# A change to a kernel

A Trainium2 kernel in raw Bass. Each change is traced through the code before it is run; then its result is given, and at the end why.

## The inputs

From the reference program:

~~~python
kernel_name = 'mk_early_fusion_d1_tok_img1024_r4_3ef7e2'
~~~

The reference program's inputs, by name, type and shape:

~~~text
x: float32 [4, 1, 512, 256]
txt: float32 [4, 32, 256]
L0_tok_w_qkv: float32 [768, 256]
L0_tok_b_qkv: float32 [768]
L0_tok_w_out: float32 [256, 256]
L0_tok_b_out: float32 [256]
L0_attn_W1: float32 [256, 768]
L0_attn_b1: float32 [768]
L0_attn_W2: float32 [256, 256]
L0_attn_b2: float32 [256]
L0_ffn_router_weight: float32 [32, 256]
L0_ffn_e_score_correction_bias: float32 [32]
L0_ffn_gate_up_proj: float32 [32, 256, 256]
L0_ffn_down_proj: float32 [32, 256, 128]
L0_ffn_shared_gate: float32 [512, 256]
L0_ffn_shared_up: float32 [512, 256]
L0_ffn_shared_down: float32 [256, 512]
~~~

## The kernel

This version passes the check below. Parts that the changes do not touch are left out, as marked.

~~~python
from contextlib import ExitStack
import concourse.bass as bass
from concourse import mybir
ALU = mybir.AluOpType
ACT = mybir.ActivationFunctionType
AX = mybir.AxisListType
F32 = mybir.dt.float32
BF16 = mybir.dt.bfloat16
I32 = mybir.dt.int32
U32 = mybir.dt.uint32
P = 128
NB, S_IMG, S_TXT, D = 4, 512, 32, 256
S_ALL = S_IMG + S_TXT
T_ALL = NB * S_ALL
NT = T_ALL // P
HEADS, HD = 16, 16
GROUPS, GH = 4, 4
KC = D // P
PARTS = 3
STACK = 6 * HD
E, TOPK, INTER, SHARED, CAP = 32, 8, 128, 512, 512
LIMIT, ROUTE_SCALE, LN_EPS = 7.0, 2.5, 1e-5
CT = CAP // P
SCALE = HD ** -0.5
class Turns:
    def __init__(self, banks, segments):
        self.place, self.per = {}, {}
        before = [0] * banks
        for segment, names in segments:
            count = [0] * banks
            for i, name in enumerate(names):
                bank = i % banks
                count[bank] += 1
                self.place[segment, name] = (bank, before[bank] + count[bank])
            self.per[segment] = count
            times = NB - 2 if segment == "middle" else 1
            before = [x + times * y for x, y in zip(before, count)]
    def of(self, segment, b, name):
        bank, n = self.place[segment, name]
        if segment == "middle":
            return bank, (b * self.per[segment][bank]) + (n - self.per[segment][bank])
        return bank, n
def attention_layer(nc, tag, causal, xT, w_qk, b_qk, w_v, b_v, w_o, b_o, consts, qk_dram, residual, txt, y_dram,
                    ynT_dram, yn_dram=None, router=None, odds_dram=None):
    S = S_ALL if causal else S_IMG
    TAIL = S - S_IMG
    KT = S_IMG // P
    VT = KT + (1 if causal else 0)
    R = STACK + 2
    G = GROUPS
    ORDER = (0, 2, 1, 3)
# ... lines 52 to 61 left out
    MU, SU = len(max_units), len(score_units)
    units_of = [[u for u, (j, _) in enumerate(score_units) if j == jj] for jj in range(KT)]
    NPROB = sum(len(us) for us in units_of)
    v_pairs = [(t, min(t + 2, VT)) for t in range(0, VT, 2)]
    def score_steps(g):
        out, at = [], 0
        for j in range(KT):
            ahead = min(SU, units_of[j][-1] + 3)
            out += [("s", g, u) for u in range(at, ahead)] + [("av", g, j)]
            at = max(at, ahead)
        out += [("s", g, u) for u in range(at, SU)]
        return out + ([("ot", g)] if TAIL else [])
    def output_steps():
        c = [("ct", i) for i in range(len(v_pairs))]
        p = [("cp", i) for i in range(len(v_pairs))]
        return [c[0], c[1], p[0]] + ([c[2], p[1], p[2]] if len(c) > 2 else [p[1]])
    def norm_steps():
        return [x for i in range(len(v_pairs)) for x in (("nm", i), ("nx", i))] + \
            ([("lg",)] if router is not None else []) + [("store_norm",)]
    def project_steps():
        return ([("qt",)] if TAIL else []) + [("qk", m) for m in range(4)]
    def turned(db, g):
        return [("on", db, g)] + ([("nt", db, g)] if TAIL else [])
    def body_steps(first, last):
        out = []
        for k in range(G):
# ... lines 88 to 91 left out
            def put(lo, hi, steps):
                at.extend((lo + (hi - lo) * (i + 0.5) / len(steps), x) for i, x in enumerate(steps))
# ... lines 94 to 121 left out
    MISC_KINDS = ("tr", "ot", "on", "nt", "qt", "qk", "v", "ct", "cp", "nx", "lg", "text")
# ... lines 123 to 125 left out
    with ctx:
        def sb(name, shape, dt):
            return ctx.enter_context(nc.sbuf_tensor(f"{tag}_{name}", shape, dt))
        def ps(name, shape, dt):
            return ctx.enter_context(nc.psum_tensor(f"{tag}_{name}", shape, dt))
        def sem(name):
            return ctx.enter_context(nc.semaphore(f"{tag}_{name}"))
# ... lines 133 to 181 left out
        s_const = sem("constants_loaded")
# ... lines 183 to 206 left out
        s_out = sem("rows_stored")
# ... lines 208 to 219 left out
        YN = 16 * (1 + (4 if yn_dram is not None else 0))
        CONSTS = 16 * (9 + (1 if router is not None else 0))
        MROW = 16 * (4 if TAIL else 2)
        NP_ = len(v_pairs)
# ... lines 224 to 234 left out
        def width(j):
            return S_IMG - (P * j if causal else 0)
# ... lines 237 to 607 left out
        def _(pool):
            pool.memset(v_ones[:], 1.0).then_inc(s_preset, 1)
            pool.memset(eps[:], LN_EPS).then_inc(s_set, 1)
            pool.memset(minus_half[:], -0.5).then_inc(s_set, 1)
            pool.sem_inc(s_yn_out, YN)
            for q in (*s_exp, s_o_read, *s_ms_read, s_base):
                pool.sem_inc(q, 1)
            pool.sem_inc(s_mx_free, 2)
            pool.sem_inc(s_av_done, KT)
            for q in (*s_mrow, s_out):
                pool.sem_inc(q, 16)
            pool.wait_ge(s_const, CONSTS)
            pool.wait_ge(s_set, 2)
            def handle(segment, b, x):
                if x[0] in ("cp", "text"):
                    lo, hi = v_pairs[x[1]] if x[0] == "cp" else (0, 1)
                    if x[0] == "cp":
                        pool.wait_ge(s_mv, (b - 1) * VT + (hi + YN0))
                    else:
                        pool.wait_ge(s_mv, 1)
                    nc.gpsimd.tensor_tensor(shifted[:, lo:hi], mean_var[:, lo:hi, 1], eps[:, 0:hi - lo], ALU.add
                                            ).then_inc(s_shift, 1)
                    if x[0] == "cp":
                        pool.wait_ge(s_shift, (b - 1) * NP_ + (x[1] + 1 + YN0))
                    else:
                        pool.wait_ge(s_shift, 1)
                    nc.gpsimd.tensor_tensor(rstd[:, lo:hi], shifted[:, lo:hi], minus_half[:, 0:hi - lo], ALU.pow
                                            ).then_inc(s_rstd, 1)
                elif x[0] == "qk":
                    step = x[1]
                    m = ORDER[step]
                    pool.wait_ge(s_high, b * 4 + (step + 5))
                    nc.gpsimd.tensor_tensor(qk_rest[:, m, :], qk_full[:, m, :], qk_part[:, m, 0, :],
                                            ALU.subtract).then_inc(s_rest, 1)
                    for ss in ((step - 1,) if step < 3 else (2, 3)):
                        if ss >= 0:
                            mm = ORDER[ss]
                            pool.wait_ge(s_mid, b * 4 + (ss + 5))
                            nc.gpsimd.tensor_tensor(qk_part[:, mm, 2, :], qk_rest[:, mm, :], qk_part[:, mm, 1, :],
                                                    ALU.subtract).then_inc(s_low, 1)
                elif x[0] == "load_res":
                    pool.wait_ge(s_out, (b - 1) * (16 * NP_) + 16)
                    pool.wait_ge(s_res, b * 32)
                    nc.gpsimd.tensor_tensor(base[:, 0:KT, :], res[:, 0:KT, :],
                                            bo[:, None, :].to_broadcast([P, KT, D]), ALU.add)
                    nc.gpsimd.tensor_tensor(base[0:TAIL, KT, :], res[0:TAIL, KT, :], bo[0:TAIL, :],
                                            ALU.add).then_inc(s_base, 1)
            run(pool, handle)
        @block.vector
        def _(dve):
# ... lines 658 to 663 left out
            def statistics(lo, hi, before):
                for t in range(lo, hi):
                    nc.vector.bn_stats(stats[:, t, :], y_rows[:, t, :]).then_inc(s_stats, 1)
                dve.wait_ge(s_stats, before + (hi - lo))
                dve.sem_inc(s_dve, 1)
                for t in range(lo, hi):
                    nc.vector.bn_aggr(mean_var[:, t, :], stats[:, t, :]).then_inc(s_mv, 1)
            def normalize(lo, hi):
                for t in range(lo, hi):
                    nc.vector.tensor_scalar(yn[:, t, :], y_rows[:, t, :], mean_var[:, t, 0:1], rstd[:, t:t + 1],
                                            ALU.subtract, ALU.mult).then_inc(s_yn, 1)
            def handle(segment, b, x):
# ... lines 676 to 679 left out
                if kind == "mx":
# ... lines 681 to 694 left out
                    if u == MU - 1:
# ... lines 696 to 698 left out
                        if TAIL:
                            nc.vector.tensor_tensor(neg_max_t[:, g % 2, 2:3], neg_max_t[:, g % 2, 0:1],
                                                    neg_max_t[:, g % 2, 1:2], ALU.min).then_inc(s_negt, 1)
                            dve.wait_ge(s_negt, b * G + (db * G + g + 1))
                            nc.vector.tensor_copy(max_part_t[:, g % 2, 0:1], neg_max_t[:, g % 2, 2:3]
# ... lines 704 to 710 left out
                elif kind in ("on", "nt"):
# ... lines 712 to 719 left out
                    nc.vector.tensor_tensor(
                        o_rows[r, lo:hi, 64 * g:64 * g + 64].rearrange("p t (h d) -> p t h d", h=GH), o[:, :, :, 0:HD],
                        o_inv[r, g, lo:hi, :, None].to_broadcast([r.stop, hi - lo, GH, HD]), ALU.mult).then_inc(read, 1)
                elif kind == "v":
                    lo, hi = v_pairs[x[1]]
# ... lines 725 to 733 left out
                elif kind == "cp":
                    lo, hi = v_pairs[x[1]]
                    dve.wait_ge(s_ms_ready[bank], n)
                    if lo == 0:
                        dve.wait_ge(s_out, (b - 1) * (16 * NP_) + 16)
                        if residual is not None:
                            dve.wait_ge(s_base, b + 1)
# ... lines 741 to 785 left out
def experts_layer(nc, h_dram, xnT_dram, xn_dram, odds_dram, slots_dram, w, out):
    ctx = ExitStack()
    with ctx:
        def sb(name, shape, dt, where=ctx):
            return where.enter_context(nc.sbuf_tensor(f"e_{name}", shape, dt))
        def sem(name):
            return ctx.enter_context(nc.semaphore(f"e_{name}"))
        idf = sb("ident", [P, P], F32)
        step_rows = sb("step_rows", [P, E + 1, 2, CT], F32)
        with ExitStack() as early:
            def se(name, shape, dt):
                return sb(name, shape, dt, early)
            h = se("h", [P, NT, D], F32)
            xT = se("xT", [P, KC, T_ALL], F32)
            bias = se("bias", [P, E], F32)
            before = se("before", [P, P], BF16)
            ones = se("ones", [P, P], BF16)
            iota_bf = se("iota_bf", [P, 32], BF16)
            token = se("token", [P, 1], F32)
            spare = se("spare", [P, E * CT], F32)
# ... lines 806 to 817 left out
            lo = se("lo", [P, NT, E], BF16)
            one_hi = se("one_hi", [P, NT, E, 32], BF16)
            lo_token = se("lo_token", [P, NT, E, 2, 16], BF16)
            parts = se("parts", [P, 8, 4, 2, 16], F32)
            table = se("table", [P, 8, 16], F32)
            rows = se("rows", [P, P], F32)
            s_gu = se("s_gu", [P, KC, 2 * SHARED], F32)
            s_down = se("s_down", [P, SHARED // P, D], F32)
            s_silu = se("s_silu", [P, 2, 512], F32)
            s_up = se("s_up", [P, 2, 512], F32)
            s_rows = se("s_rows", [P, 2, D], F32)
            s_h = se("s_h", [P, 2, SHARED // P, 512], F32)
            bank = [early.enter_context(nc.psum_tensor(f"e_t{i}", [P, 512], F32)) for i in range(4)]
            yb = [early.enter_context(nc.psum_tensor(f"e_y{i}", [P, 512], F32)) for i in range(2)]
            pr = early.enter_context(nc.psum_tensor("e_pr", [P, 512], F32))
            pt = early.enter_context(nc.psum_tensor("e_pt", [P, 512], F32))
            (s_in, s_x, s_x_rest, s_xn_out, s_const, s_shared, s_down_in, s_odds, s_v, s_chosen, s_pos, s_onehot, s_lo, s_tile, s_table, s_table_read, s_rows_out, s_rows_in,
             s_rows_turned, s_tab, s_gain, s_sgu, s_silu_done, s_hid, s_y, s_y_read, s_added, s_out, s_zero) = [
                sem(n) for n in (
                    "h_loaded", "xT_loaded", "xT_rest_loaded", "gains_stored", "router_constants", "shared_weights", "shared_down_loaded", "odds_loaded",
                    "vector_steps", "chosen_ready", "pos_ready", "onehot_ready", "low_onehot_ready",
                    "tile_numbers_ready", "table_ready", "table_read", "table_stored", "table_loaded",
                    "table_turned", "table_rows_ready", "gains_ready", "shared_gate_up", "shared_silu",
                    "shared_hidden", "shared_y", "shared_y_read", "shared_y_added", "rows_stored", "step_rows_zeroed")]
            block = early.enter_context(nc.Block())
            F = SHARED // P
            chunks = [(512 * c, min(512, T_ALL - 512 * c)) for c in range(-(-T_ALL // 512))]
            chunk_of = [range(lo // P, (lo + wd) // P) for lo, wd in chunks]
            @block.sync
            def _(sp):
                sp.dma_start(scores[:], odds_dram.rearrange("(n p) e -> p n e", p=P)).then_inc(s_odds, 16)
                sp.dma_start(bias[:], w["e_bias"]).then_inc(s_odds, 16)
                features = xnT_dram.rearrange("(c p) t -> p c t", p=P)
                sp.dma_start(s_gu[:], w["s_gu"]).then_inc(s_shared, 16)
                sp.dma_start(xT[:, :, 0:512], features[:, :, 0:512]).then_inc(s_x, 16)
                for dst, src in ((idf, w["ident_f"]), (before, w["before"]), (ones, w["ones_bf"]),
                                 (iota_bf, w["iota_bf"]), (token, w["token"]), (spare, w["spare"])):
                    sp.dma_start(dst[:], src).then_inc(s_const, 16)
                sp.dma_start(xT[:, :, 512:], features[:, :, 512:]).then_inc(s_x_rest, 16)
                sp.dma_start(s_down[:], w["s_down"]).then_inc(s_down_in, 16)
                rows_of = h_dram.rearrange("(n p) d -> p n d", p=P)
                sp.dma_start(h[:], rows_of).then_inc(s_in, 16)
                sp.wait_ge(s_in, 16)
                sp.dma_start(out[T_ALL:T_ALL + CAP, :].rearrange("(n p) d -> p n d", p=P), h[:, 0:CT]
                             ).then_inc(s_out, 16)
                by_row = xn_dram.rearrange("(n p) d -> p n d", p=P)
                sp.wait_ge(s_gain, 1)
                sp.dma_start(by_row[:, :, D:D + E], gain[:]).then_inc(s_xn_out, 16)
                out_rows = out[0:T_ALL, :].rearrange("(n p) d -> p n d", p=P)
                for c in range(3):
                    sp.wait_ge(s_added, 2 + chunk_of[c].stop)
                    sp.dma_start(out_rows[:, chunk_of[c].start:chunk_of[c].stop],
                                 h[:, chunk_of[c].start:chunk_of[c].stop]).then_inc(s_out, 16)
                sp.wait_ge(s_tab, 4)
                sp.dma_start(slots_dram.rearrange("(g p l) -> p g l", p=P, l=16), table[:]).then_inc(s_rows_out, 16)
                sp.wait_ge(s_rows_out, 16)
                sp.dma_start(rows[:], slots_dram.rearrange("(r s) -> r s", s=P)).then_inc(s_rows_in, 16)
                sp.wait_ge(s_added, 2 + NT)
                sp.dma_start(out_rows[:, chunk_of[3].start:NT], h[:, chunk_of[3].start:NT]).then_inc(s_out, 16)
                sp.wait_ge(s_xn_out, 16)
                sp.wait_ge(s_out, 16 * 5)
            @block.gpsimd
            def _(pool):
                pool.sem_inc(s_hid, 2)
                pool.sem_inc(s_y_read, 2)
                pool.sem_inc(s_added, 2)
                pool.wait_ge(s_out, 16)
                def hidden(c):
                    wd = chunks[c][1]
                    for f in range(F):
                        n = F * c + f
                        if f == 1 and c > 0:
                            add(c - 1)
                        pool.wait_ge(s_silu_done, n + 1)
                        nc.gpsimd.tensor_tensor(s_h[:, c % 2, f, 0:wd], s_silu[:, n % 2, 0:wd],
                                                s_up[:, n % 2, 0:wd], ALU.mult).then_inc(s_hid, 1)
                def add(c):
                    for t in chunk_of[c]:
                        pool.wait_ge(s_y_read, t + 3)
                        nc.gpsimd.tensor_tensor(h[:, t, :], h[:, t, :], s_rows[:, t % 2], ALU.add
                                                ).then_inc(s_added, 1)
                for c in range(len(chunks)):
                    hidden(c)
                add(len(chunks) - 1)
            @block.scalar
            def _(act):
                def silu(c):
                    wd = chunks[c][1]
                    for f in range(F):
                        n = F * c + f
                        act.wait_ge(s_sgu, n + 1)
                        act.wait_ge(s_hid, n + 1)
                        nc.scalar.activation(s_silu[:, n % 2, 0:wd], bank[2 * (n % 2)][:, 0:wd], ACT.Silu)
                        nc.scalar.copy(s_up[:, n % 2, 0:wd], bank[2 * (n % 2) + 1][:, 0:wd]).then_inc(s_silu_done, 1)
                        if f == 0 and c > 0:
                            results(c - 1)
                def results(c):
                    for t in chunk_of[c]:
                        act.wait_ge(s_y, t + 1)
                        act.wait_ge(s_added, t + 1)
                        nc.scalar.copy(s_rows[:, t % 2], yb[t % 2][:, 0:D]).then_inc(s_y_read, 1)
                silu(0)
                silu(1)
                act.wait_ge(s_lo, 1)
                for t in range(NT):
                    i = nc.scalar.activation(lo_token[:, t, :, 1, :], lo_token[:, t, :, 0, :], ACT.Copy, scale=float(t))
                i.then_inc(s_tile, 1)
                for c in range(2, len(chunks)):
                    silu(c)
                results(len(chunks) - 1)
            @block.tensor
            def _(pe):
                pe.wait_ge(s_x, 16)
                def gate_up(c):
                    at, wd = chunks[c]
                    for f in range(F):
                        n = F * c + f
                        pe.wait_ge(s_hid, n + 1)
                        for half in range(2):
                            for ch in range(KC):
                                mm = pe.matmul(bank[2 * (n % 2) + half][:, 0:wd],
                                               s_gu[:, ch, SHARED * half + P * f:SHARED * half + P * f + P],
                                               xT[:, ch, at:at + wd], start=(ch == 0), stop=(ch == KC - 1))
                        mm.then_inc(s_sgu, 1)
                        if f == 0 and c > 0:
                            down(c - 1)
                def down(c):
                    if c == 0:
                        pe.wait_ge(s_down_in, 16)
                    pe.wait_ge(s_hid, F * (c + 1) + 2)
                    for t in chunk_of[c]:
                        pe.wait_ge(s_y_read, t + 1)
                        o = P * t - chunks[c][0]
                        for f in range(F):
                            mm = pe.matmul(yb[t % 2][:, 0:D], s_h[:, c % 2, f, o:o + P], s_down[:, f, :],
                                           start=(f == 0), stop=(f == F - 1))
                        mm.then_inc(s_y, 1)
                pe.wait_ge(s_shared, 16)
                gate_up(0)
                pe.wait_ge(s_chosen, 1)
                pe.wait_ge(s_const, 16 * 6)
                pe.matmul(pt[:, 0:E], before[:, :], chosen_bf[:, 0, :], start=True, stop=True)
                pe.matmul(pr[:, :], before[:, :], chosen_bf[:, 1:NT, :].rearrange("p t e -> p (t e)"), start=True,
                          stop=False)
                for t in reversed(range(NT - 1)):
                    mm = pe.matmul(pr[:, E * t:].rearrange("p (t e) -> p t e", e=E), ones[:, :],
                                   chosen_bf[:, t, None, :].to_broadcast([P, NT - 1 - t, E]), start=False,
                                   stop=(t == 0), skip_group_check=(t > 0))
                mm.then_inc(s_pos, 1)
                pe.wait_ge(s_x_rest, 16)
                gate_up(1)
                gate_up(2)
                for part in range(2):
                    pe.wait_ge(s_onehot, 1) if part == 0 else pe.wait_ge(s_table_read, 1)
                    for g in range(4 * part, 4 * part + 4):
                        for t in range(NT):
                            mm = pe.matmul(pt[:, P * (g % 4):P * (g % 4) + P],
                                           one_hi[:, t, 4 * g:4 * g + 4, :].rearrange("p e a -> p (e a)"),
                                           lo_token[:, t, 4 * g:4 * g + 4, :, :].rearrange("p e k b -> p (e k b)"),
                                           start=(t == 0), stop=(t == NT - 1))
                    mm.then_inc(s_table, 1)
                gate_up(3)
                gate_up(4)
                down(4)
                pe.wait_ge(s_rows_in, 16)
                pe.transpose(bank[0][:, 0:P], rows[:, :], idf[:, :]).then_inc(s_rows_turned, 1)
            @block.vector
            def _(dve):
                nc.vector.memset(step_rows[:], 0.0).then_inc(s_zero, 1)
                steps = [0]
                def then(i):
                    steps[0] += 1
                    i.then_inc(s_v, 1)
                    dve.wait_ge(s_v, steps[0])
                v = nc.vector
                dve.wait_ge(s_odds, 32)
                then(v.tensor_scalar(scores[:], scores[:], 1.0, None, ALU.add))
                then(v.reciprocal(scores[:], scores[:]))
# ... lines 996 to 1001 left out
                then(i)
                v.tensor_tensor(chosen_bf[:], struck[:], ranked[:], ALU.not_equal).then_inc(s_chosen, 1)
                then(v.tensor_tensor(left[:], struck[:], ranked[:], ALU.is_equal))
                dve.wait_ge(s_chosen, 1)
                then(v.tensor_tensor(gain[:], scores[:], chosen_bf[:], ALU.mult))
                then(v.tensor_reduce(total[:], gain[:], AX.X, ALU.add))
# ... lines 1008 to 1010 left out
                v.tensor_tensor(gain[:], gain[:], total[:, :, None].to_broadcast([P, NT, E]), ALU.mult
                                ).then_inc(s_gain, 1)
                dve.wait_ge(s_const, 16 * 6)
                dve.wait_ge(s_pos, 1)
                v.scalar_tensor_tensor(pos_i[:, 0, :], left[:, 0, :], 4096.0, pt[:, 0:E], ALU.mult, ALU.add)
                then(v.scalar_tensor_tensor(pos_i[:, 1:NT, :], left[:, 1:NT, :], 4096.0,
# ... lines 1017 to 1021 left out
                v.tensor_tensor(lo_token[:, :, :, 0, :], lo[:, :, :, None].to_broadcast([P, NT, E, 16]),
                                iota_bf[:, None, None, 0:16].to_broadcast([P, NT, E, 16]), ALU.is_equal
                                ).then_inc(s_lo, 1)
                v.tensor_tensor(one_hi[:], hi[:, :, :, None].to_broadcast([P, NT, E, 32]),
                                iota_bf[:, None, None, :].to_broadcast([P, NT, E, 32]), ALU.is_equal)
                dve.wait_ge(s_tile, 1)
                v.tensor_scalar(lo_token[:, :, :, 0, :], lo_token[:, :, :, 0, :], token[:, 0:1], None, ALU.mult
                                ).then_inc(s_onehot, 1)
                for part in range(2):
                    dve.wait_ge(s_table, part + 1)
                    then(v.tensor_copy(parts[:, 4 * part:4 * part + 4],
                                       pt[:, :].rearrange("p (g e k b) -> p g e k b", g=4, e=4, k=2)))
                    dve.sem_inc(s_table_read, 1)
                for e in range(4):
                    r = slice(32 * e, 32 * e + 32)
                    v.scalar_tensor_tensor(table[r], parts[r, :, e, 1, :], float(P), parts[r, :, e, 0, :], ALU.mult,
                                           ALU.add).then_inc(s_tab, 1)
                dve.wait_ge(s_rows_turned, 1)
                dve.wait_ge(s_zero, 1)
                of_slot = bank[0][:, 0:P]
                by_expert = of_slot.rearrange("p (n c) -> p n c", c=CT)
# ... lines 1043 to 1048 left out
        ROW = D + E
        gate_up = sb("gate_up", [P, 2, KC, 2 * INTER], F32)
        down = sb("down", [P, 2, D], F32)
# ... lines 1052 to 1054 left out
        xgT = sb("xgT", [P, 2, KC, CAP], F32)
        g_lim = sb("g_lim", [P, 2, CAP], F32)
        u_lim = sb("u_lim", [P, 2, CAP], F32)
        silu = sb("silu", [P, 2, CAP], F32)
        hid = sb("hid", [P, 2, CAP], F32)
        y = sb("y", [P, 2, CT, D], F32)
        tp = ctx.enter_context(nc.psum_tensor("e_tp", [P, KC, 512], F32))
        gu = [ctx.enter_context(nc.psum_tensor(f"e_gu{i}", [P, 2, 512], F32)) for i in range(2)]
        yp = ctx.enter_context(nc.psum_tensor("e_yp", [P, 2, 512], F32))
        q_w = [sem(f"gate_up{k}_loaded") for k in range(2)]
        q_wd = [sem(f"down{k}_loaded") for k in range(2)]
        q_g = [sem(f"rows{k}_gathered") for k in range(2)]
        q_sc = sem("results_added")
        (q_now, q_pool, q_turned, q_xT, q_gain, q_gu, q_gl, q_ul, q_silu, q_hid, q_y, q_yr) = [
            sem(n) for n in ("step_rows_ready", "pool_waited", "rows_turned", "xT_taken",
                             "gains_taken", "gate_up_ready",
                             "gate_limited", "up_limited", "silu_ready", "hidden_ready", "y_ready", "y_weighed")]
        block = ctx.enter_context(nc.Block())
        HALF = E // 2
        @block.sync
        def _(sp):
            def load_gate_up(n, k):
                sp.dma_start(gate_up[:, k], w["gate_up"][bass.ds(n, 1)].rearrange("e p c o -> p (e c) o")
                             ).then_inc(q_w[k], 16)
            def load_down(n, k):
                sp.dma_start(down[:, k], w["down"][bass.ds(n, 1)].rearrange("e p o -> p (e o)")
                             ).then_inc(q_wd[k], 16)
            for k in range(2):
                load_gate_up(k, k)
                load_down(k, k)
            sp.wait_ge(q_gu, 2)
            load_gate_up(2, 0)
            with sp.Fori(0, HALF - 2) as i:
                sp.wait_ge(q_gu, 4 * i + 4)
                load_gate_up(2 * i + 3, 1)
                sp.wait_ge(q_y, 2 * i + 1)
                load_down(2 * i + 2, 0)
                sp.wait_ge(q_gu, 4 * i + 6)
                load_gate_up(2 * i + 4, 0)
                sp.wait_ge(q_y, 2 * i + 2)
                load_down(2 * i + 3, 1)
            sp.wait_ge(q_gu, 2 * (E - 2))
            load_gate_up(E - 1, 1)
            sp.wait_ge(q_y, E - 3)
            load_down(E - 2, 0)
            sp.wait_ge(q_y, E - 2)
            load_down(E - 1, 1)
        @block.gpsimd
        def _(pool):
            pool.sem_inc(q_xT, 1)
            pool.sem_inc(q_ul, 2)
            pool.sem_inc(q_yr, 1)
            def gather(k):
                for c in range(CT):
                    pool.indirect_dma_start(xg[:, k, c, :], None, xn_dram,
                                            bass.IndirectOffsetOnAxis(now[:, k, 0, c:c + 1], 0)
                                            ).then_inc(q_g[k], 16)
            def add(k):
                for c in range(CT):
                    pool.indirect_dma_start(out, bass.IndirectOffsetOnAxis(now[:, k, 1, c:c + 1], 0),
                                            y[:, 1 - k, c, :], None, compute_op=ALU.add).then_inc(q_sc, 16)
            def ready():
                pool.sem_inc(q_pool, 1)
            for k in range(2):
                pool.wait_ge(q_now, k + 1)
                gather(k)
            def step(i, k, rows=True, results=True, first=False):
                n = 2 * i + k
                pool.wait_ge(q_now, n + 3)
                if rows:
                    pool.wait_ge(q_gain, n + 1)
                    pool.wait_ge(q_turned, n + 1)
                    ready()
                    gather(k)
                if results:
                    pool.wait_ge(q_yr, n + 1)
                    if not first:
                        pool.wait_ge(q_sc, (16 * CT) * n - 16 * CT)
                    ready()
                    add(k)
            step(0, 0, results=False)
            step(0, 1, first=True)
            with pool.Fori(1, HALF - 1) as i:
                for k in range(2):
                    step(i, k)
            for k in range(2):
                step(HALF - 1, k, rows=False)
            step(HALF, 0, rows=False)
            pool.wait_ge(q_sc, 16 * CT * E)
        @block.tensor
        def _(pe):
            def turn(n, i, k):
                pe.wait_ge(q_g[k], 16 * CT * (i + 1))
                pe.wait_ge(q_xT, 2 * n + 1)
                for ch in range(KC):
                    for c in range(CT):
                        mm = pe.transpose(tp[:, ch, P * c:P * c + P], xg[:, k, c, P * ch:P * ch + P], idf[:, :])
                mm.then_inc(q_turned, 1)
            def compute(n, i, k):
                pe.wait_ge(q_w[k], 16 * (i + 1))
                pe.wait_ge(q_xT, 2 * n + 3)
                pe.wait_ge(q_ul, n + 1)
                for half in range(2):
                    for ch in range(KC):
                        mm = pe.matmul(gu[k][:, half, :], gate_up[:, k, ch, INTER * half:INTER * half + INTER],
                                       xgT[:, k, ch, :], start=(ch == 0), stop=(ch == KC - 1))
                    mm.then_inc(q_gu, 1)
            def finish(n, i, k):
                pe.wait_ge(q_wd[k], 16 * (i + 1))
                pe.wait_ge(q_hid, n + 1)
                pe.wait_ge(q_yr, n + 1)
                for c in range(CT):
                    mm = pe.matmul(yp[:, c // 2, D * (c % 2):D * (c % 2) + D], hid[:, k, P * c:P * c + P], down[:, k, :],
                                   start=True, stop=True)
                mm.then_inc(q_y, 1)
            turn(0, 0, 0)
            compute(0, 0, 0)
            turn(1, 0, 1)
            with pe.Fori(0, HALF - 1) as i:
                n = 2 * i
                compute(n + 1, i, 1)
                turn(n + 2, i + 1, 0)
                finish(n, i, 0)
                compute(n + 2, i + 1, 0)
                turn(n + 3, i + 1, 1)
                finish(n + 1, i, 1)
            compute(E - 1, HALF - 1, 1)
            finish(E - 2, HALF - 1, 0)
            finish(E - 1, HALF - 1, 1)
        @block.scalar
        def _(act):
            def take(n, k):
                act.wait_ge(q_turned, n + 1)
                for ch in range(KC):
                    nc.scalar.copy(xgT[:, k, ch, :], tp[:, ch, :]).then_inc(q_xT, 1)
            def gate(n, k):
                act.wait_ge(q_gl, n + 1)
                nc.scalar.activation(silu[:, k, :], g_lim[:, k, :], ACT.Silu).then_inc(q_silu, 1)
            def result(n, k, first=False):
                act.wait_ge(q_y, n + 1)
                act.wait_ge(q_gain, n + 1)
                if not first:
                    act.wait_ge(q_sc, (16 * CT) * n - 16 * CT)
                for c in range(CT):
                    a = nc.scalar.activation(y[:, k, c, :], yp[:, c // 2, D * (c % 2):D * (c % 2) + D], ACT.Copy,
                                             scale=gains[:, k, c:c + 1])
                a.then_inc(q_yr, 1)
            take(0, 0)
            gate(0, 0)
            take(1, 1)
            for k in range(2):
                gate(k + 1, 1 - k)
                take(k + 2, k)
                result(k, k, first=True)
            with act.Fori(1, HALF - 1) as i:
                for k in range(2):
                    gate(2 * i + (k + 1), 1 - k)
                    take(2 * i + (k + 2), k)
                    result(2 * i + k, k)
            gate(E - 1, 1)
            result(E - 2, 0)
            result(E - 1, 1)
        @block.vector
        def _(dve):
            v = nc.vector
            def stage(m, k, added=True):
                if added:
                    dve.wait_ge(q_sc, (16 * CT) * m - 2 * (16 * CT))
                v.tensor_scalar(now[:, k], step_rows[:, bass.ds(m, 1)].rearrange("p m a c -> p (m a) c"), 1.0, None,
                                ALU.mult).then_inc(q_now, 1)
            def take_gains(n, i, k):
                dve.wait_ge(q_g[k], 16 * CT * (i + 1))
                dve.wait_ge(q_yr, n)
                v.tensor_scalar(gains[:, k, :], xg[:, k, :, bass.ds(n + D, 1)].rearrange("p c g -> p (c g)"), 1.0,
                                None, ALU.mult).then_inc(q_gain, 1)
            def limit(n, k):
                dve.wait_ge(q_gu, 2 * n + 1)
                v.tensor_scalar(g_lim[:, k, :], gu[k][:, 0, :], LIMIT, None, ALU.min).then_inc(q_gl, 1)
                dve.wait_ge(q_gu, 2 * n + 2)
                v.tensor_scalar(u_lim[:, k, :], gu[k][:, 1, :], LIMIT, -LIMIT, ALU.min, ALU.max).then_inc(q_ul, 1)
            def hidden(n, k):
                dve.wait_ge(q_ul, n + 3)
                dve.wait_ge(q_silu, n + 1)
                v.tensor_tensor(hid[:, k, :], silu[:, k, :], u_lim[:, k, :], ALU.mult).then_inc(q_hid, 1)
            for k in range(2):
                v.tensor_scalar(now[:, k, 0, :], step_rows[:, E - 2 + k, 0, :], 1.0, None, ALU.mult
                                ).then_inc(q_now, 1)
            for k in range(2):
                dve.wait_ge(q_g[k], 16 * CT)
                v.tensor_scalar(gains[:, k, :], xg[:, k, :, D + k], 1.0, None, ALU.mult).then_inc(q_gain, 1)
                if k == 0:
                    stage(0, 0, added=False)
            limit(0, 0)
            hidden(0, 0)
            def step(i, k, added=True):
                n = 2 * i + k
                limit(n + 1, 1 - k)
                stage(n + 1, 1 - k, added)
                hidden(n + 1, 1 - k)
                take_gains(n + 2, i + 1, k)
            for k in range(2):
                step(0, k, added=False)
            with dve.Fori(1, HALF - 1) as i:
                for k in range(2):
                    step(i, k)
            limit(E - 1, 1)
            stage(E - 1, 1)
            hidden(E - 1, 1)
            stage(E, 0)
def expert_inputs(router_weight, e_bias, gate_up, down, shared_gate, shared_up, shared_down):
    import numpy as np
    return {
# ... lines 1267 to 1285 left out
ATTENTION = ("wqk", "bqk", "wv", "bv", "wo", "bo")
def early_fusion(nc, a, out):
    def scratch(name, shape, dt):
        return nc.dram_tensor(name, shape, dt, kind="Internal").ap()
# ... lines 1290 to 1303 left out
def kernel(x, txt, L0_tok_w_qkv, L0_tok_b_qkv, L0_tok_w_out, L0_tok_b_out, L0_attn_W1, L0_attn_b1, L0_attn_W2,
# ... lines 1305 to 1322 left out
    aps = {k: nc.dram_tensor("in_" + k, v.shape, mybir.dt.from_np(v.dtype), kind="ExternalInput").ap()
           for k, v in arrays.items()}
    out = nc.dram_tensor("out", [T_ALL + CAP, D], F32, kind="ExternalOutput").ap()
# ... lines 1326 to 1329 left out
~~~

## The check

Each version is built for the chip and then run in the instruction-level simulator with its race detector on. The run must end, and the outputs must be finite and agree with the reference within bounds. A version can fail by a data race, a semaphore race, a deadlock, NaN or inf, wrong values, a read of memory that it has not written, or a refusal by the build. The simulator fills memory that was never written with NaN and refuses most reads of bytes that still belong to an earlier tile.

## Change 1, to the kernel above

~~~diff
--- before.py
+++ after.py
@@ -21,6 +21,7 @@
 E, TOPK, INTER, SHARED, CAP = 32, 8, 128, 512, 512
 LIMIT, ROUTE_SCALE, LN_EPS = 7.0, 2.5, 1e-5
 CT = CAP // P
+LATER = 12
 SCALE = HD ** -0.5
 class Turns:
     def __init__(self, banks, segments):
@@ -792,11 +793,14 @@
             return ctx.enter_context(nc.semaphore(f"e_{name}"))
         idf = sb("ident", [P, P], F32)
         step_rows = sb("step_rows", [P, E + 1, 2, CT], F32)
+        xT = sb("xT", [P, KC, T_ALL], F32)
+        s_gu = sb("s_gu", [P, KC, 2 * SHARED], F32)
+        s_down = sb("s_down", [P, SHARED // P, D], F32)
+        FIRST = NT - LATER
         with ExitStack() as early:
             def se(name, shape, dt):
                 return sb(name, shape, dt, early)
             h = se("h", [P, NT, D], F32)
-            xT = se("xT", [P, KC, T_ALL], F32)
             bias = se("bias", [P, E], F32)
             before = se("before", [P, P], BF16)
             ones = se("ones", [P, P], BF16)
@@ -821,8 +825,6 @@
             parts = se("parts", [P, 8, 4, 2, 16], F32)
             table = se("table", [P, 8, 16], F32)
             rows = se("rows", [P, P], F32)
-            s_gu = se("s_gu", [P, KC, 2 * SHARED], F32)
-            s_down = se("s_down", [P, SHARED // P, D], F32)
             s_silu = se("s_silu", [P, 2, 512], F32)
             s_up = se("s_up", [P, 2, 512], F32)
             s_rows = se("s_rows", [P, 2, D], F32)
@@ -831,17 +833,17 @@
             yb = [early.enter_context(nc.psum_tensor(f"e_y{i}", [P, 512], F32)) for i in range(2)]
             pr = early.enter_context(nc.psum_tensor("e_pr", [P, 512], F32))
             pt = early.enter_context(nc.psum_tensor("e_pt", [P, 512], F32))
-            (s_in, s_x, s_x_rest, s_xn_out, s_const, s_shared, s_down_in, s_odds, s_v, s_chosen, s_pos, s_onehot, s_lo, s_tile, s_table, s_table_read, s_rows_out, s_rows_in,
-             s_rows_turned, s_tab, s_gain, s_sgu, s_silu_done, s_hid, s_y, s_y_read, s_added, s_out, s_zero) = [
+            (s_in, s_x, s_xn_out, s_const, s_shared, s_down_in, s_odds, s_v, s_chosen, s_pos, s_onehot, s_lo, s_tile, s_table, s_table_read, s_rows_out, s_rows_in,
+             s_rows_turned, s_tab, s_gain, s_sgu, s_silu_done, s_hid, s_y, s_y_read, s_added, s_past, s_out, s_zero) = [
                 sem(n) for n in (
-                    "h_loaded", "xT_loaded", "xT_rest_loaded", "gains_stored", "router_constants", "shared_weights", "shared_down_loaded", "odds_loaded",
+                    "h_loaded", "xT_loaded", "gains_stored", "router_constants", "shared_weights", "shared_down_loaded", "odds_loaded",
                     "vector_steps", "chosen_ready", "pos_ready", "onehot_ready", "low_onehot_ready",
                     "tile_numbers_ready", "table_ready", "table_read", "table_stored", "table_loaded",
                     "table_turned", "table_rows_ready", "gains_ready", "shared_gate_up", "shared_silu",
-                    "shared_hidden", "shared_y", "shared_y_read", "shared_y_added", "rows_stored", "step_rows_zeroed")]
+                    "shared_hidden", "shared_y", "shared_y_read", "shared_y_added", "rows_past_tokens_stored", "rows_stored", "step_rows_zeroed")]
             block = early.enter_context(nc.Block())
             F = SHARED // P
-            chunks = [(512 * c, min(512, T_ALL - 512 * c)) for c in range(-(-T_ALL // 512))]
+            chunks = [(512 * c, min(512, FIRST * P - 512 * c)) for c in range(-(-FIRST * P // 512))]
             chunk_of = [range(lo // P, (lo + wd) // P) for lo, wd in chunks]
             @block.sync
             def _(sp):
@@ -849,22 +851,23 @@
                 sp.dma_start(bias[:], w["e_bias"]).then_inc(s_odds, 16)
                 features = xnT_dram.rearrange("(c p) t -> p c t", p=P)
                 sp.dma_start(s_gu[:], w["s_gu"]).then_inc(s_shared, 16)
-                sp.dma_start(xT[:, :, 0:512], features[:, :, 0:512]).then_inc(s_x, 16)
+                sp.dma_start(xT[:, :, 0:FIRST * P], features[:, :, 0:FIRST * P]).then_inc(s_x, 16)
                 for dst, src in ((idf, w["ident_f"]), (before, w["before"]), (ones, w["ones_bf"]),
                                  (iota_bf, w["iota_bf"]), (token, w["token"]), (spare, w["spare"])):
                     sp.dma_start(dst[:], src).then_inc(s_const, 16)
-                sp.dma_start(xT[:, :, 512:], features[:, :, 512:]).then_inc(s_x_rest, 16)
+                sp.dma_start(xT[:, :, FIRST * P:], features[:, :, FIRST * P:]).then_inc(s_x, 16)
                 sp.dma_start(s_down[:], w["s_down"]).then_inc(s_down_in, 16)
                 rows_of = h_dram.rearrange("(n p) d -> p n d", p=P)
                 sp.dma_start(h[:], rows_of).then_inc(s_in, 16)
                 sp.wait_ge(s_in, 16)
                 sp.dma_start(out[T_ALL:T_ALL + CAP, :].rearrange("(n p) d -> p n d", p=P), h[:, 0:CT]
-                             ).then_inc(s_out, 16)
+                             ).then_inc(s_past, 16)
                 by_row = xn_dram.rearrange("(n p) d -> p n d", p=P)
                 sp.wait_ge(s_gain, 1)
                 sp.dma_start(by_row[:, :, D:D + E], gain[:]).then_inc(s_xn_out, 16)
                 out_rows = out[0:T_ALL, :].rearrange("(n p) d -> p n d", p=P)
-                for c in range(3):
+                sp.dma_start(out_rows[:, FIRST:NT], h[:, FIRST:NT]).then_inc(s_out, 16)
+                for c in range(len(chunks)):
                     sp.wait_ge(s_added, 2 + chunk_of[c].stop)
                     sp.dma_start(out_rows[:, chunk_of[c].start:chunk_of[c].stop],
                                  h[:, chunk_of[c].start:chunk_of[c].stop]).then_inc(s_out, 16)
@@ -872,16 +875,15 @@
                 sp.dma_start(slots_dram.rearrange("(g p l) -> p g l", p=P, l=16), table[:]).then_inc(s_rows_out, 16)
                 sp.wait_ge(s_rows_out, 16)
                 sp.dma_start(rows[:], slots_dram.rearrange("(r s) -> r s", s=P)).then_inc(s_rows_in, 16)
-                sp.wait_ge(s_added, 2 + NT)
-                sp.dma_start(out_rows[:, chunk_of[3].start:NT], h[:, chunk_of[3].start:NT]).then_inc(s_out, 16)
                 sp.wait_ge(s_xn_out, 16)
-                sp.wait_ge(s_out, 16 * 5)
+                sp.wait_ge(s_x, 32)
+                sp.wait_ge(s_out, 16 * (1 + len(chunks)))
             @block.gpsimd
             def _(pool):
                 pool.sem_inc(s_hid, 2)
                 pool.sem_inc(s_y_read, 2)
                 pool.sem_inc(s_added, 2)
-                pool.wait_ge(s_out, 16)
+                pool.wait_ge(s_past, 16)
                 def hidden(c):
                     wd = chunks[c][1]
                     for f in range(F):
@@ -916,18 +918,15 @@
                         act.wait_ge(s_y, t + 1)
                         act.wait_ge(s_added, t + 1)
                         nc.scalar.copy(s_rows[:, t % 2], yb[t % 2][:, 0:D]).then_inc(s_y_read, 1)
-                silu(0)
-                silu(1)
+                for c in range(len(chunks)):
+                    silu(c)
+                results(len(chunks) - 1)
                 act.wait_ge(s_lo, 1)
                 for t in range(NT):
                     i = nc.scalar.activation(lo_token[:, t, :, 1, :], lo_token[:, t, :, 0, :], ACT.Copy, scale=float(t))
                 i.then_inc(s_tile, 1)
-                for c in range(2, len(chunks)):
-                    silu(c)
-                results(len(chunks) - 1)
             @block.tensor
             def _(pe):
-                pe.wait_ge(s_x, 16)
                 def gate_up(c):
                     at, wd = chunks[c]
                     for f in range(F):
@@ -952,8 +951,6 @@
                             mm = pe.matmul(yb[t % 2][:, 0:D], s_h[:, c % 2, f, o:o + P], s_down[:, f, :],
                                            start=(f == 0), stop=(f == F - 1))
                         mm.then_inc(s_y, 1)
-                pe.wait_ge(s_shared, 16)
-                gate_up(0)
                 pe.wait_ge(s_chosen, 1)
                 pe.wait_ge(s_const, 16 * 6)
                 pe.matmul(pt[:, 0:E], before[:, :], chosen_bf[:, 0, :], start=True, stop=True)
@@ -964,9 +961,11 @@
                                    chosen_bf[:, t, None, :].to_broadcast([P, NT - 1 - t, E]), start=False,
                                    stop=(t == 0), skip_group_check=(t > 0))
                 mm.then_inc(s_pos, 1)
-                pe.wait_ge(s_x_rest, 16)
-                gate_up(1)
-                gate_up(2)
+                pe.wait_ge(s_shared, 16)
+                pe.wait_ge(s_x, 32)
+                for c in range(len(chunks)):
+                    gate_up(c)
+                down(len(chunks) - 1)
                 for part in range(2):
                     pe.wait_ge(s_onehot, 1) if part == 0 else pe.wait_ge(s_table_read, 1)
                     for g in range(4 * part, 4 * part + 4):
@@ -976,9 +975,6 @@
                                            lo_token[:, t, 4 * g:4 * g + 4, :, :].rearrange("p e k b -> p (e k b)"),
                                            start=(t == 0), stop=(t == NT - 1))
                     mm.then_inc(s_table, 1)
-                gate_up(3)
-                gate_up(4)
-                down(4)
                 pe.wait_ge(s_rows_in, 16)
                 pe.transpose(bank[0][:, 0:P], rows[:, :], idf[:, :]).then_inc(s_rows_turned, 1)
             @block.vector
@@ -1058,6 +1054,9 @@
         silu = sb("silu", [P, 2, CAP], F32)
         hid = sb("hid", [P, 2, CAP], F32)
         y = sb("y", [P, 2, CT, D], F32)
+        s_silu = sb("s_silu2", [P, 512], F32)
+        s_h = sb("s_h2", [P, SHARED], F32)
+        s_rows = sb("s_rows2", [P, D], F32)
         tp = ctx.enter_context(nc.psum_tensor("e_tp", [P, KC, 512], F32))
         gu = [ctx.enter_context(nc.psum_tensor(f"e_gu{i}", [P, 2, 512], F32)) for i in range(2)]
         yp = ctx.enter_context(nc.psum_tensor("e_yp", [P, 2, 512], F32))
@@ -1065,6 +1064,9 @@
         q_wd = [sem(f"down{k}_loaded") for k in range(2)]
         q_g = [sem(f"rows{k}_gathered") for k in range(2)]
         q_sc = sem("results_added")
+        (q_sgu, q_ssilu, q_shid, q_sy, q_srows, q_sadd) = [
+            sem(n) for n in ("later_shared_gate_up", "later_shared_silu", "later_shared_hidden", "later_shared_y",
+                             "later_shared_rows", "later_shared_added")]
         (q_now, q_pool, q_turned, q_xT, q_gain, q_gu, q_gl, q_ul, q_silu, q_hid, q_y, q_yr) = [
             sem(n) for n in ("step_rows_ready", "pool_waited", "rows_turned", "xT_taken",
                              "gains_taken", "gate_up_ready",
@@ -1104,8 +1106,9 @@
             pool.sem_inc(q_xT, 1)
             pool.sem_inc(q_ul, 2)
             pool.sem_inc(q_yr, 1)
-            def gather(k):
-                for c in range(CT):
+            pool.sem_inc(q_srows, 1)
+            def gather(k, cs=range(CT)):
+                for c in cs:
                     pool.indirect_dma_start(xg[:, k, c, :], None, xn_dram,
                                             bass.IndirectOffsetOnAxis(now[:, k, 0, c:c + 1], 0)
                                             ).then_inc(q_g[k], 16)
@@ -1118,14 +1121,26 @@
             for k in range(2):
                 pool.wait_ge(q_now, k + 1)
                 gather(k)
-            def step(i, k, rows=True, results=True, first=False):
+            def add_shared(i):
+                pool.wait_ge(q_sc, (16 * CT) * (2 * i + 1))
+                pool.wait_ge(q_srows, i + 2)
+                ready()
+                pool.dma_start(out[bass.ds(i * P + FIRST * P, P), :], s_rows[:, :], accum_op=ALU.add
+                               ).then_inc(q_sadd, 16)
+            def step(i, k, rows=True, results=True, first=False, shared=False):
                 n = 2 * i + k
                 pool.wait_ge(q_now, n + 3)
                 if rows:
                     pool.wait_ge(q_gain, n + 1)
                     pool.wait_ge(q_turned, n + 1)
                     ready()
-                    gather(k)
+                    if shared:
+                        gather(k, range(CT // 2))
+                        add_shared(i - 1)
+                        gather(k, range(CT // 2, CT))
+                        pool.wait_ge(q_sadd, 16 * i)
+                    else:
+                        gather(k)
                 if results:
                     pool.wait_ge(q_yr, n + 1)
                     if not first:
@@ -1134,7 +1149,10 @@
                     add(k)
             step(0, 0, results=False)
             step(0, 1, first=True)
-            with pool.Fori(1, HALF - 1) as i:
+            with pool.Fori(1, LATER + 1) as i:
+                for k in range(2):
+                    step(i, k, shared=(k == 0))
+            with pool.Fori(LATER + 1, HALF - 1) as i:
                 for k in range(2):
                     step(i, k)
             for k in range(2):
@@ -1170,14 +1188,42 @@
             turn(0, 0, 0)
             compute(0, 0, 0)
             turn(1, 0, 1)
-            with pe.Fori(0, HALF - 1) as i:
+            def shared_gate_up(i):
+                pe.wait_ge(q_ul, 2 * i + 4)
+                for half in range(2):
+                    for f in range(SHARED // P):
+                        for ch in range(KC):
+                            mm = pe.matmul(gu[1][:, half, P * f:P * f + P],
+                                           s_gu[:, ch, SHARED * half + P * f:SHARED * half + P * f + P],
+                                           xT[:, ch, bass.ds(i * P + FIRST * P, P)], start=(ch == 0),
+                                           stop=(ch == KC - 1))
+                mm.then_inc(q_sgu, 1)
+            def shared_down(i):
+                pe.wait_ge(q_xT, 4 * i + 9)
+                pe.wait_ge(q_shid, i + 1)
+                for f in range(SHARED // P):
+                    mm = pe.matmul(tp[:, 0, 0:D], s_h[:, P * f:P * f + P], s_down[:, f, :], start=(f == 0),
+                                   stop=(f == SHARED // P - 1))
+                mm.then_inc(q_sy, 1)
+            def two_steps(i, shared):
                 n = 2 * i
                 compute(n + 1, i, 1)
+                if shared:
+                    pe.wait_ge(q_srows, i + 1)
                 turn(n + 2, i + 1, 0)
                 finish(n, i, 0)
                 compute(n + 2, i + 1, 0)
+                if shared:
+                    shared_gate_up(i)
                 turn(n + 3, i + 1, 1)
                 finish(n + 1, i, 1)
+                if shared:
+                    shared_down(i)
+            with pe.Fori(0, LATER) as i:
+                two_steps(i, True)
+            pe.wait_ge(q_srows, LATER + 1)
+            with pe.Fori(LATER, HALF - 1) as i:
+                two_steps(i, False)
             compute(E - 1, HALF - 1, 1)
             finish(E - 2, HALF - 1, 0)
             finish(E - 1, HALF - 1, 1)
@@ -1202,15 +1248,20 @@
             take(0, 0)
             gate(0, 0)
             take(1, 1)
-            for k in range(2):
-                gate(k + 1, 1 - k)
-                take(k + 2, k)
-                result(k, k, first=True)
-            with act.Fori(1, HALF - 1) as i:
+            def two_steps(i, shared, first=False):
                 for k in range(2):
-                    gate(2 * i + (k + 1), 1 - k)
-                    take(2 * i + (k + 2), k)
-                    result(2 * i + k, k)
+                    n = 2 * i + k
+                    gate(n + 1, 1 - k)
+                    if shared and k == 1:
+                        act.wait_ge(q_sgu, i + 1)
+                        nc.scalar.activation(s_silu[:, :], gu[1][:, 0, :], ACT.Silu).then_inc(q_ssilu, 1)
+                    take(n + 2, k)
+                    result(n, k, first)
+            two_steps(0, True, first=True)
+            with act.Fori(1, LATER) as i:
+                two_steps(i, True)
+            with act.Fori(LATER, HALF - 1) as i:
+                two_steps(i, False)
             gate(E - 1, 1)
             result(E - 2, 0)
             result(E - 1, 1)
@@ -1246,17 +1297,26 @@
                     stage(0, 0, added=False)
             limit(0, 0)
             hidden(0, 0)
-            def step(i, k, added=True):
-                n = 2 * i + k
-                limit(n + 1, 1 - k)
-                stage(n + 1, 1 - k, added)
-                hidden(n + 1, 1 - k)
-                take_gains(n + 2, i + 1, k)
-            for k in range(2):
-                step(0, k, added=False)
-            with dve.Fori(1, HALF - 1) as i:
+            def two_steps(i, shared, first=False):
                 for k in range(2):
-                    step(i, k)
+                    n = 2 * i + k
+                    limit(n + 1, 1 - k)
+                    stage(n + 1, 1 - k, added=not first)
+                    hidden(n + 1, 1 - k)
+                    if shared and k == 1:
+                        dve.wait_ge(q_ssilu, i + 1)
+                        v.tensor_tensor(s_h[:, :], s_silu[:, :], gu[1][:, 1, :], ALU.mult).then_inc(q_shid, 1)
+                    take_gains(n + 2, i + 1, k)
+                if shared:
+                    dve.wait_ge(q_sy, i + 1)
+                    if not first:
+                        dve.wait_ge(q_sadd, 16 * i)
+                    v.tensor_scalar(s_rows[:, :], tp[:, 0, 0:D], 1.0, None, ALU.mult).then_inc(q_srows, 1)
+            two_steps(0, True, first=True)
+            with dve.Fori(1, LATER) as i:
+                two_steps(i, True)
+            with dve.Fori(LATER, HALF - 1) as i:
+                two_steps(i, False)
             limit(E - 1, 1)
             stage(E - 1, 1)
             hidden(E - 1, 1)
~~~

### Trace

1. The diff in order.
 - LATER = 12, so FIRST = 17 - 12 = 5.
 - xT, s_gu, s_down move from `early` to the outer scope.
 - s_x_rest goes, s_past comes; `chunks` covers 640 tokens.
 - SP: the xT split is at column 640, both parts on s_x. Past-token rows go on s_past. h[:, 5:17] is stored directly. Final waits change.
 - ACT: all silu chunks and results now precede the tile numbers.
 - PE: position matmuls first, then gate_up, down, tables.
 - Second block: s_silu2, s_h2, s_rows2, and six q_ semaphores.
 - Pool: split gather plus `add_shared`. PE: shared matmuls in gu[1] and tp bank 0. ACT: extra Silu. DVE: extra product and a row copy.

2. Early shapes. chunks = (0,512), (512,128); chunk_of = 0..3 and 4..4. Chunk 1 in `down` has o = 512 - 512 = 0, inside the 128 written columns.

3. Early counts. s_hid starts at 2. gate_up n waits n+1, meaning products to n-2 are done, so bank pair n%2 has been read. down(0) waits 6 (four products) and down(1) waits 10 (all eight). ACT runs results(0) after n=4, results(1) after n=7. Pool's add(0) waits s_y_read t+3, and add(1) waits 7 = 2+5. ACT needs s_added 5 for t=4, which is three adds. All are reachable.

4. Does the moved order lock? ACT's tile numbers now wait for results(1), which needs Pool, which needs s_past. SP issues that store after only s_in. DVE waits s_tile, PE waits s_onehot after down(1). SP waits s_gain, which the printed DVE code gives before s_pos is needed. No cycle.

5. Removed waits. The PE start wait on s_x is replaced by `pe.wait_ge(s_x, 32)` before gate_up. Both loads share s_x, but every wait is for the full 32, so a partial mix cannot satisfy it. The final transpose overwrites bank[0]; down(1)'s s_hid 10 puts the ACT reads before it.

6. Stores. h[:, 5:17] is touched by no Pool add (t is 0..4), so the direct store only shares reads. h[:, 0:4] is read by the past-token store; Pool waits s_past 16 before any add. s_out gets 1 + 2 increments, and SP waits 48. Thus `out` is complete before the second block.

7. Space. Carried buffers: 17408 + 8192 + 4096 = 29696 bytes; new ones 2048 + 2048 + 1024. The visible second-block tensors are around 50 KB, so this is far from the limit. PSUM stays at 2+4+2 = 8 banks. Python rebinding of s_silu, s_h, s_rows comes after `early` has closed. The e_ names are distinct.

8. Are gu[1]'s bytes free for `shared_gate_up(i)`? q_ul is 2 preset, and limit(m) makes it m+3. The wait 2i+4 means limit(2i+1) has finished both halves. That was the last expert in gu[1]. At i=0 it is 4, at i=11 it is 26. compute(2i+2) uses gu[0].

9. The next writer of gu[1] is compute(2i+3), whose q_ul wait is only 2i+4 and does not cover the shared reads. PE runs `shared_down(i)` first, with `pe.wait_ge(q_shid, i + 1)`. DVE gives q_shid after reading half 1, having waited q_ssilu, which ACT gives after reading half 0. That closes it, i=11 included.

10. tp bank 0. take(m) brings q_xT to 2m+3; 4i+9 is take(2i+3), the last turn before the shared down. DVE reads tp, then q_srows becomes i+2. The next trip's turn waits q_srows (i+1)+1, the same number. After the loop, `pe.wait_ge(q_srows, LATER + 1)` wants 13 = 1+12. At i=0 the wait for 1 is the preset; DVE's first increment needs q_sy, which PE gives later.

11. Matmul layout. Each bank holds four 128-column groups, run one after another. A later `first_mm` clears bits but leaves data, as the Trainium skill's "PSUM — Partial Sum Buffer" states, and no finished group accumulates again. Output is feature by token, s_h is lhsT with feature as K, giving token by D. Largest xT column end is 16*128+128 = 2176, exactly T_ALL.

12. s_silu: ACT's write i follows q_sgu i+1; PE had waited q_shid i before that. s_h: DVE waited q_sy i before rewriting it. s_rows: DVE waits q_sadd 16i, i.e. add_shared(i-1) landed. Its DVE product has one PSUM input and one SBUF input, which is legal.

13. DRAM accumulation. Pool trip i, k=0 (n=2i): adds issued so far are 2i-1. `add_shared(i-1)` waits q_sc 64*(2i-1), all of them; i=1 gives 64, i=12 gives 1472. It writes rows (i-1+5)*128 onward. Then `pool.wait_ge(q_sadd, 16 * i)` precedes the next expert add. "DMA: Bandwidth & Descriptors" requires such a wait between accumulates on the same bytes and puts accumulation on GpSimd; both hold.

14. Split gather. Could a reader take half the rows? Turn and take_gains both wait q_g[0] 64(i+2), the full four pieces. The DVE overwrite of now[:, 0] still comes after take_gains.

15. Can the split gather lock? Its second half needs q_srows i+1, from DVE's trip i-1, needing PE shared_down(i-1). That needs take(2i+1), fed by q_g[1] 64(i+1) from Pool step(i-1,1). All earlier. DVE's q_sadd 16(i-1) comes from Pool step(i-1,0), earlier too.

16. Middle trip i=5. PE compute(11), q_srows 6, turn(12), finish(10), compute(12), q_ul 14, shared gate. ACT: gate(11), take(12), result(10), gate(12), q_sgu 6, Silu, take(13), result(11). gate(12) needs DVE limit(12), after take_gains(12), which needs q_yr 12 = result(10): earlier on ACT. turn(13) needs Pool step(5,1), needing q_now 14 from stage(11). finish(11) needs q_hid 12 from hidden(11). shared_down needs take(13) and q_shid 6, before DVE's take_gains(13). DVE then needs q_sy 6 and q_sadd 80, from Pool step(5,0). No cycle.

17. Trip totals: PE 0..11, ACT and DVE 0 then 1..11, Pool 1..12. Twelve each. Remainders: 12..14 on PE, ACT, DVE; 13..14 on Pool. SP's q_gu and q_y counts are untouched.

18. Builder behaviour for `accum_op` and a register offset in a matmul operand is not settled here; DVE already uses bass.ds operands, and nothing printed contradicts either.

19. Weighing: no fault was found. The riskiest access is the shared write and read of gu[1] against compute(2i+3), closed by `pe.wait_ge(q_shid, i + 1)`. The DRAM add is closed by the q_sc and q_sadd waits. The forecast is a pass, with residual risk in the build.

Verdict before the run: it passes the check (chance of passing: 85 in 100).

### Result

The version passed the check.

## Why change 1 passed

A near version failed with a semaphore race:

~~~text
SemaphoreRace: Pool (I-9245) waits for semaphore $228 e_rows_stored >= 16, which can be met by SP (I-9224) (incremented it to 16) and also by SP (I-9227) (incremented it to 32): on hardware the wait may pass after either.
~~~

From that version to this one:

~~~diff
--- before.py
+++ after.py
@@ -835,5 +835,5 @@
             pt = early.enter_context(nc.psum_tensor("e_pt", [P, 512], F32))
             (s_in, s_x, s_xn_out, s_const, s_shared, s_down_in, s_odds, s_v, s_chosen, s_pos, s_onehot, s_lo, s_tile, s_table, s_table_read, s_rows_out, s_rows_in,
-             s_rows_turned, s_tab, s_gain, s_sgu, s_silu_done, s_hid, s_y, s_y_read, s_added, s_out, s_zero) = [
+             s_rows_turned, s_tab, s_gain, s_sgu, s_silu_done, s_hid, s_y, s_y_read, s_added, s_past, s_out, s_zero) = [
                 sem(n) for n in (
                     "h_loaded", "xT_loaded", "gains_stored", "router_constants", "shared_weights", "shared_down_loaded", "odds_loaded",
@@ -841,5 +841,5 @@
                     "tile_numbers_ready", "table_ready", "table_read", "table_stored", "table_loaded",
                     "table_turned", "table_rows_ready", "gains_ready", "shared_gate_up", "shared_silu",
-                    "shared_hidden", "shared_y", "shared_y_read", "shared_y_added", "rows_stored", "step_rows_zeroed")]
+                    "shared_hidden", "shared_y", "shared_y_read", "shared_y_added", "rows_past_tokens_stored", "rows_stored", "step_rows_zeroed")]
             block = early.enter_context(nc.Block())
             F = SHARED // P
@@ -862,5 +862,5 @@
                 sp.wait_ge(s_in, 16)
                 sp.dma_start(out[T_ALL:T_ALL + CAP, :].rearrange("(n p) d -> p n d", p=P), h[:, 0:CT]
-                             ).then_inc(s_out, 16)
+                             ).then_inc(s_past, 16)
                 by_row = xn_dram.rearrange("(n p) d -> p n d", p=P)
                 sp.wait_ge(s_gain, 1)
@@ -878,5 +878,5 @@
                 sp.wait_ge(s_xn_out, 16)
                 sp.wait_ge(s_x, 32)
-                sp.wait_ge(s_out, 16 * (2 + len(chunks)))
+                sp.wait_ge(s_out, 16 * (1 + len(chunks)))
             @block.gpsimd
             def _(pool):
@@ -884,5 +884,5 @@
                 pool.sem_inc(s_y_read, 2)
                 pool.sem_inc(s_added, 2)
-                pool.wait_ge(s_out, 16)
+                pool.wait_ge(s_past, 16)
                 def hidden(c):
                     wd = chunks[c][1]
~~~

The easiest place to break is Pool's opening wait, which protects `h[:, 0:CT]` while SP stores it past the tokens. In the kernel before the change that wait stood on `s_out` and was safe. SP's next `s_out` store sat behind `sp.wait_ge(s_added, 2 + chunk_of[c].stop)`, and Pool does the adds that meet it only after passing its own wait.

The change adds a store of `h[:, FIRST:NT]` on `s_out` with no `s_added` wait in front. `sp.wait_ge(s_gain, 1)` does not depend on Pool or on the first store. In the near version both stores raised `s_out` ahead of Pool's `pool.wait_ge(s_out, 16)`, and the message says that wait "can be met by SP (I-9224) (incremented it to 16) and also by SP (I-9227) (incremented it to 32)". These are the past-token store and the direct store, the first two that SP issues on `s_out`.

This version gives the first store `.then_inc(s_past, 16)` and Pool `pool.wait_ge(s_past, 16)`, so one DMA alone can meet the wait. SP's last wait drops from 64 to 48.

The rule comes from the message and from the Trainium skill's "DMA: Bandwidth & Descriptors": two DMAs in flight on one semaphore can fill a count before the first has landed. On a chip Pool could then add into rows still being stored (not run).

The trace in hindsight. The forecast was right. Step 6 decided it with "Pool waits s_past 16 before any add", but it never tested why `s_out` could no longer serve, so the main risk was closed by a fact and not by an argument. Step 5 applied the full-count rule to `s_x` correctly.

Step 7 is false in "around 50 KB": the printed second-block buffers, from `gate_up` to `y`, add up to 38,912 bytes, or 44,032 with the three new ones. The conclusion on space stands.

The pass settles step 18's doubt about the build for `accum_op` and the register offset in a matmul operand. Steps 8 to 16 recount correctly.

To carry over. When a new DMA increments a semaphore that another engine already waits on, check that it is issued only after that wait has passed or only after the increments that the wait counts have arrived; if neither holds, the wait needs a semaphore of its own or the full count of all the DMAs in flight.
